# A change to a kernel

A Trainium2 kernel in raw Bass. Each change is traced through the code before it is run; then its result is given, and at the end why.

## The inputs

The reference program's inputs, by name, type and shape:

~~~text
L0_attn_x: float32 [1, 2048, 128]
L0_attn_W_q: float32 [128, 1024]
L0_attn_W_k: float32 [128, 1024]
L0_attn_W_v: float32 [128, 1024]
L0_attn_W_o: float32 [1024, 128]
L0_ffn_router_w: float32 [8, 128]
L0_ffn_expert_bias: float32 [8]
L0_ffn_w1: float32 [8, 256, 128]
L0_ffn_w3: float32 [8, 256, 128]
L0_ffn_w2: float32 [8, 128, 256]
L0_ffn_sw1: float32 [2, 256, 128]
L0_ffn_sw3: float32 [2, 256, 128]
L0_ffn_sw2: float32 [2, 128, 256]
L1_attn_A_log: float32 [128, 16]
L1_attn_W_delta: float32 [128, 128]
L1_attn_W_B: float32 [128, 16]
L1_attn_W_C: float32 [128, 16]
L1_attn_ln_gamma: float32 [128]
L1_attn_ln_beta: float32 [128]
L1_attn_W_ctx: float32 [128, 128]
L1_attn_context_scale: float32 []
L1_attn_W_imp: float32 [128, 128]
L1_ffn_Wr: float32 [128, 8]
L1_ffn_W1: float32 [8, 128, 512]
L1_ffn_b1: float32 [8, 512]
L1_ffn_W2: float32 [8, 512, 128]
L1_ffn_b2: float32 [8, 128]
~~~

## The kernel

This version passes the check below. Parts that the changes do not touch are left out, as marked.

~~~python
from contextlib import ExitStack
import concourse.bass as bass
from concourse import mybir
P = 128
D = 128
T = 2048
NT = T // P
GT = 4
G = GT * P
NG = NT // GT
H, DK = 16, 64
NP = H // 2
# ... lines 13 to 17 left out
NF = FF // P
# ... lines 19 to 34 left out
def use_of(slot, job, last=NT):
    b = bank_of(job)
    mine = [j for j in JOBS if bank_of(j) == b]
    first = [j for j in mine if j in STAGE1]
    if isinstance(slot, int) and slot == 0:
        return first.index(job) + 1
    if isinstance(slot, int) and slot == last:
# ... lines 42 to 44 left out
class Steps:
    def __init__(self, eng, sem, base=0):
        self.eng, self.sem, self.base, self.n = eng, sem, base, 0
    def mark(self, ins):
        ins.then_inc(self.sem, 1)
        self.n += 1
    def wait(self):
        self.eng.wait_ge(self.sem, self.base + self.n)
def sandwich(nc, a, out):
    with ExitStack() as ctx:
        def sb(name, shape, dt=F32):
            return ctx.enter_context(nc.sbuf_tensor(name, shape, dt))
        def sem(name):
            return ctx.enter_context(nc.semaphore(name))
        bank = [ctx.enter_context(nc.psum_tensor(f"bank{i}", [P, G], F32)) for i in range(8)]
        ident = sb("ident", [P, P])
        mask = sb("mask", [P, G])
        rank = sb("rank", [P, NT, E0])
        select = sb("select", [96, 2 * NS, P], BF16)
        neg_half = sb("neg_half", [P, NT])
# ... lines 65 to 67 left out
        xn = sb("xn", [P, NT, D])
        xT = sb("xT", [P, T])
# ... lines 70 to 77 left out
        r_val = sb("r_val", [P, GT, D])
        r_new = sb("r_new", [P, GT, D])
        m_stats = sb("m_stats", [P, GT, 6])
        m_mv = sb("m_mv", [P, GT, 2])
        m_var = sb("m_var", [P, GT])
        m_rstd = sb("m_rstd", [P, GT])
        Wq = sb("Wq", [P, H * DK])
        Wk = sb("Wk", [P, H * DK])
        Wv = sb("Wv", [P, H * DK])
# ... lines 87 to 91 left out
        bias = sb("bias", [P, NT, E0])
# ... lines 93 to 101 left out
        W_ctx = sb("W_ctx", [P, D])
        negA = sb("negA", [P, NS])
        expA = sb("expA", [P, NS])
        gamma = sb("gamma", [P, 1])
        beta = sb("beta", [P, 1])
        ctx_scale = sb("ctx_scale", [P, 1])
        state = sb("state", [P, NS])
# ... lines 109 to 115 stand in the diff
        Wr = sb("Wr", [P, E1])
        b1s = sb("b1s", [P, 2, NF])
        b2s = sb("b2s", [1, 2 * D])
        pooled = sb("pooled", [P, 2])
        pool_part = sb("pool_part", [P, NG])
        lg = sb("lg", [1, 8])
# ... lines 122 to 127 left out
        arena = attention_only.enter_context(nc.sbuf_tensor("arena", [P, ARENA], F32))
# ... lines 129 to 154 left out
        sil = xn[:, GT:3 * GT, :].rearrange("p (m k) d -> p m (k d)", m=2)
        acc = xn[:, 3 * GT:, :]
# ... lines 157 to 166 left out
        y_n, z_T, ctx_v = [arena[:, i * 2 * G:(i + 1) * 2 * G].rearrange("p (b t) -> p b t", b=2)
                           for i in range(3)]
        B_bank = (0, 1, 6, 7)
        delta_g = part(G)
        at[0] = 0
        w1s = part(2 * FF).rearrange("p (k f) -> p k f", k=2)
        w2s = part(2 * FF).rearrange("p (k d) -> p k d", k=2)
        w2w = part(2 * FF).rearrange("p (v d) -> p v d", v=2 * NF)
        hg = [part(G) for _ in range(2 * NF)]
        b2c = part(G).rearrange("p (k d) -> p k d", k=GT)
# ... lines 177 to 183 stand in the diff
        wr_in = sem("wr_in")
        const_set = sem("const_set")
        n_step = sem("n_step")
        n_var_ready = sem("n_var_ready")
        n_rstd_ready = sem("n_rstd_ready")
        xn_ready = sem("xn_ready")
        xT_filled = sem("xT_filled")
        xT_ready = sem("xT_ready")
# ... lines 192 to 200 left out
        m_var_ready = sem("m_var_ready")
        m_rstd_ready = sem("m_rstd_ready")
# ... lines 203 to 234 left out
        yT_ready = sem("yT_ready")
        ytok_filled = sem("ytok_filled")
        yn_ready = sem("yn_ready")
        zT_filled = sem("zT_filled")
        zT_ready = sem("zT_ready")
        ctx_filled = sem("ctx_filled")
# ... lines 241 to 246 stand in the diff
        pick_step = sem("pick_step")
        idx_ready = sem("idx_ready")
        dif_ready = sem("dif_ready")
        dexp_ready = sem("dexp_ready")
        wrow_ready = sem("wrow_ready")
# ... lines 252 to 259 left out
        ff_step = sem("ff_step")
        x_final = sem("x_final")
        out_done = sem("out_done")
        block = ctx.enter_context(nc.Block())
        x_dram = a["x"].rearrange("(t p) d -> p t d", p=P)
# ... lines 265 to 278 stand in the diff
            sp.dma_start(rank[:], a["rank"]).then_inc(moe_in, 16)
            sp.dma_start(w1T[:, 0:E0], a["w1T"]).then_inc(moe_in, 16)
            sp.dma_start(w1T[:, E0:], a["sw1T"]).then_inc(moe_in, 16)
            sp.dma_start(w3T[:, 0:E0], a["w3T"]).then_inc(moe_in, 16)
            sp.dma_start(w3T[:, E0:], a["sw3T"]).then_inc(moe_in, 16)
            sp.dma_start(w2T[:, 0:E0], a["w2T"]).then_inc(moe_in, 16)
            sp.dma_start(w2T[:, E0:], a["sw2T"]).then_inc(moe_in, 16)
            sp.dma_start(select[:], a["select"]).then_inc(ssm_in, 16)
            sp.dma_start(W_delta[:], a["W_delta"]).then_inc(ssm_in, 16)
            for c in range(3):
                sp.dma_start(W_BC3[:, 32 * c:32 * c + NS], a["W_B"]).then_inc(ssm_in, 16)
                sp.dma_start(W_BC3[:, 32 * c + NS:32 * c + 32], a["W_C"]).then_inc(ssm_in, 16)
            sp.dma_start(W_ctx[:], a["W_ctx"]).then_inc(ssm_in, 16)
            sp.dma_start(expA[:], a["A_log"]).then_inc(ssm_in, 16)
            sp.dma_start(gamma[:], a["gamma"]).then_inc(ssm_in, 16)
            sp.dma_start(beta[:], a["beta"]).then_inc(ssm_in, 16)
            sp.dma_start(ctx_scale[:], a["ctx_scale"]).then_inc(ssm_in, 16)
            sp.dma_start(Wr[:], a["Wr"]).then_inc(wr_in, 16)
            sp.wait_ge(idx_ready, 1)
            for k in range(2):
                e = sp.value_load(idx8[0:1, k:k + 1], min_val=0, max_val=E1 - 1)
                sp.dma_start(w1s[:, k, :], a["W1"][bass.ds(e, 1)].rearrange("a p f -> p (a f)")).then_inc(w1_in, 16)
                sp.dma_start(b1s[:, k, :], a["b1"][bass.ds(e, 1)].rearrange("a p f -> p (a f)")).then_inc(w1_in, 16)
                sp.dma_start(w2s[:, k, :], a["W2"][bass.ds(e, 1)].rearrange("a p f -> p (a f)")).then_inc(w2_in, 16)
                sp.dma_start(b2s[0:1, k * D:(k + 1) * D], a["b2"][bass.ds(e, 1), :]).then_inc(w2_in, 16)
            for g in range(NG):
                sp.wait_ge(x_final, g + 1)
                sp.dma_start(out_dram[:, GT * g:GT * g + GT, :], x[:, GT * g:GT * g + GT, :]).then_inc(out_done, 16)
            sp.wait_ge(out_done, 16 * NG)
        @block.gpsimd
        def _(pool):
            pool.memset(neg_half[:], -0.5).then_inc(const_set, 1)
# ... lines 311 to 319 left out
            for g in range(NG):
                t = slice(GT * g, GT * g + GT)
                pool.wait_ge(n_var_ready, g + 1)
                pool.tensor_tensor(n_rstd[:, t], n_var[:, t], neg_half[:, 0:GT], ALU.pow).then_inc(n_rstd_ready, 1)
            def result_rstd(n, cols):
                pool.wait_ge(r_var_ready, n + 1)
                pool.tensor_tensor(r_rstd[:, 0:cols], r_var[:, 0:cols], neg_half[:, 0:cols],
                                   ALU.pow).then_inc(r_rstd_ready, 1)
            def next_rstd(n, cols):
                pool.wait_ge(m_var_ready, n + 1)
                pool.tensor_tensor(m_rstd[:, 0:cols], m_var[:, 0:cols], neg_half[:, 0:cols],
                                   ALU.pow).then_inc(m_rstd_ready, 1)
            with pool.Fori(0, NT) as t:
                result_rstd(t, 1)
                next_rstd(t, 1)
# ... lines 335 to 339 left out
            for e in range(E0 + NSH):
                lower_part(e)
                if e == 2:
                    pool.wait_ge(gate_dif, 1)
                    pool.tensor_tensor(gate[:, 1, :], euler[:], gate[:, 0, :], ALU.pow).then_inc(gate_exp, 1)
            with pool.Fori(0, NG) as g:
                result_rstd(g + NT, GT)
                next_rstd(g + NT, GT)
            for g in range(NG):
                pool.wait_ge(delta_ready, g + 1)
                pool.tensor_tensor(dx[:, g * G:(g + 1) * G], delta[:, g * G:(g + 1) * G], xT[:, g * G:(g + 1) * G],
                                   ALU.mult).then_inc(dx_ready, 1)
            def state_group(g):
                for n in range(NS):
                    step = g * NS + n
                    pool.wait_ge(scan_done, step + 1)
                    pool.tensor_tensor(state[:, n:n + 1], hs[:, n % RS, G - 1:G], ones[:, 0:1],
                                       ALU.mult).then_inc(state_saved, 1)
                    pool.wait_ge(C_copied_out, step + 1)
                    if not (isinstance(step, int) and step < RS):
                        pool.wait_ge(yacc_done, step - (RS - 1))
                    pool.tensor_tensor(hc[:, n % RS, :], hs[:, n % RS, :], c_sb[:, n % RS, :],
                                       ALU.mult).then_inc(hc_done, 1)
            pool.wait_ge(state_zeroed, 1)
            state_group(0)
            with pool.Fori(1, NG) as g:
                state_group(g)
# ... lines 367 to 375 stand in the diff
            pool.tensor_tensor(dif[:, 1:2], euler[0:1, 0:1], dif[:, 0:1], ALU.pow).then_inc(dexp_ready, 1)
            with pool.Fori(0, NG) as g:
# ... lines 378 to 385 stand in the diff
                    else:
                        pe.wait_ge(xn_row_ready, GT * (g + 1))
                    if n >= 2:
                        pe.wait_ge(xT_ready, n - 1)
                    for k in range(GT):
                        last = pe.transpose(bank[6 + g % 2][:, k * P:(k + 1) * P], xn[:, GT * g + k, :], ident[:])
                    last.then_inc(xT_filled, 1)
                    if after and g:
# ... lines 394 to 401 stand in the diff
                    n = use_of(s, job)
                    if not (isinstance(n, int) and n == 1):
                        pe.wait_ge(drained[bank_of(job)], n - 1)
                def copied(slot, job):
                    pe.wait_ge(drained[bank_of(job)], use_of(slot, job))
# ... lines 407 to 455 left out
                def turn(job, src):
                    for i in range(4):
                        p = 4 * int(job[-1]) + i
                        ins = pe.transpose(bank[bank_of(job)][:, i * P:(i + 1) * P], src[:, p * P:(p + 1) * P], ident[:])
                    done(job, ins)
                if not first:
                    w_job(0)
                    w_job(1)
                    if not last:
                        if not inter:
                            pe.wait_ge(xT_ready, NG)
                        state_update(bank[6], k_tok, k_tok, S_updated)
# ... lines 468 to 474 stand in the diff
                    for n in range(4):
                        bank_free(f"b{n}")
                        if n < 3:
# ... lines 478 to 483 stand in the diff
                    bank_free("wt0")
                    turn("wt0", w_T)
# ... lines 486 to 491 stand in the diff
                                                start=True, stop=True))
                if not first:
                    for n in range(2):
                        job = f"o{n}"
                        bank_free(job)
# ... lines 497 to 533 left out
                if not first:
                    bank_free("y")
                    copied(s, "o0")
                    copied(s, "o1")
                    if not inter:
                        pe.wait_ge(wo_in, 16)
                    for p in range(NP):
                        ins = pe.matmul(bank[bank_of("y")][:, 0:D], o_T[:, p * P:(p + 1) * P], Wo[:, p, :],
# ... lines 542 to 547 stand in the diff
                    attention_slot(i * 2 + (2 + u), u)
            attention_slot(NT, 0, last=True)
            def logits(g):
                pe.wait_ge(xT_ready, NG + g + 1)
                for t in range(GT * g, GT * g + GT):
                    ins = pe.matmul(bank[5][:, t * E0:(t + 1) * E0], xT[:, t * P:(t + 1) * P], routerT[:],
# ... lines 554 to 560 stand in the diff
                pe.wait_ge(hid_ready, g * 20 + (2 * e + 2))
                if isinstance(g, int) and g == 0 and e == 1:
                    pe.wait_ge(route_step, 1)
                if e <= E0 and not (isinstance(g, int) and g == 0 and j < 2):
                    pe.wait_ge(acc_done, g * (E0 + 1) + (j if j == 0 else j - 1))
                for k in range(GT):
# ... lines 567 to 571 left out
            def next_transposes(n):
                pe.wait_ge(xn_ready, n + (1 - NG))
                for k in range(GT):
                    ins = pe.transpose(bank[6][:, k * P:(k + 1) * P], xn[:, k, :], ident[:])
                ins.then_inc(xT_filled, 1)
            def expert_group(g):
                first = isinstance(g, int)
# ... lines 579 to 608 left out
            for g in range(NG):
                pe.wait_ge(xT_ready, 2 * NG + g + 1 if g < 2 else 3 * NG)
                pe.matmul(bank[g][0:96, :], W_BC3[:], xT[:, g * G:(g + 1) * G], start=True, stop=True)
                pe.matmul(bank[4 + g][:], W_delta[:], xT[:, g * G:(g + 1) * G], start=True,
                          stop=True).then_inc(zbc_filled, 1)
            def y_sum(g, n):
                pe.wait_ge(hc_done, g * NS + (n + 1))
                if n == 0 and not isinstance(g, int):
                    pe.wait_ge(yT_ready, g)
                pe.matmul(bank[5][:], ident[:], hc[:, n % RS, :], start=(n == 0), stop=(n == NS - 1),
                          skip_group_check=True).then_inc(yacc_done, 1)
            def state_group(g):
                first = isinstance(g, int)
# ... lines 622 to 643 left out
            def tail_in(g):
                pe.wait_ge(yT_ready, g + 1)
                if g >= 2:
                    pe.wait_ge(yn_ready, g - 1)
                for k in range(GT):
                    ins = pe.transpose(bank[g % 2][:, k * P:(k + 1) * P], y_T[:, g * G + k * P:g * G + (k + 1) * P],
                                       ident[:])
# ... lines 651 to 679 stand in the diff
            pe.wait_ge(wrow_ready, 1)
            pe.wait_ge(w2_in, 64)
            pe.matmul(bank[1][:, 0:2], ones[0:1, :], wrow[:], start=True, stop=True)
            pe.matmul(bank[1][:, P:3 * P], ones[0:1, :], b2s[:], start=True, stop=True).then_inc(wb_filled, 1)
            pe.wait_ge(w1_in, 64)
            pe.wait_ge(wb_ready, 1)
            with pe.Fori(0, NG) as g:
# ... lines 687 to 694 left out
                for v in range(2 * NF):
                    pe.wait_ge(gelu_done, g * (2 * NF) + v + 1)
                    pe.matmul(bank[v % 4][:], w1s[:, v // NF, (v % NF) * P:(v % NF + 1) * P],
                              xT[:, bass.ds(g * G, G)], start=True, stop=True).then_inc(hf_filled, 1)
                    if v >= 2:
                        out_part(v - 2)
                out_part(2 * NF - 2)
# ... lines 702 to 714 stand in the diff
                now = odd
                def copy(job, dst):
                    act.wait_ge(filled[bank_of(job)], use_of(s, job))
                    act.activation(dst, bank[bank_of(job)][:], ACT.Copy).then_inc(drained[bank_of(job)], 1)
                def copy_padded(job):
                    act.wait_ge(filled[bank_of(job)], use_of(s, job))
                    p = slice(4 * int(job[-1]), 4 * int(job[-1]) + 4)
                    for r in range(2):
                        half = slice(DK * r, DK * r + DK)
                        ins = act.activation(q_pad[now][half, p, r, :],
                                             bank[bank_of(job)][half, :].rearrange("p (n t) -> p n t", n=4), ACT.Copy)
# ... lines 726 to 737 left out
                if not last:
                    copy("v0", v_tok[now][:, 0:G])
                    copy("v1", v_tok[now][:, G:2 * G])
                    if not (isinstance(s, int) and s == NT - 1):
                        tile_input(s + 1, 1 - odd)
                if not first:
                    copy("o0", o_T[:, 0:G])
                    copy("o1", o_T[:, G:2 * G])
                if not last:
                    copy("kt0", k_tok[:, 0:G])
                    copy("kt1", k_tok[:, G:2 * G])
# ... lines 749 to 754 stand in the diff
                    attention_slot(i * 2 + (2 + u), u)
# ... lines 756 to 762 stand in the diff
                dst = xT[:, g * G:(g + 1) * G] if isinstance(g, int) else xT[:, bass.ds(g * G, G)]
                act.activation(dst, bank[6][:], ACT.Copy).then_inc(xT_ready, 1)
            def expert_group(g):
                for e in range(E0 + NSH):
                    for m in range(2):
                        act.wait_ge(ab_filled, g * 20 + (2 * e + m + 1))
                        if not (isinstance(g, int) and e == 0):
                            act.wait_ge(hid_ready, g * 20 + (2 * e + m - 1))
                        act.activation(sil[:, m, :], bank[2 * m][:], ACT.Silu).then_inc(sil_ready, 1)
                    if e == 8 and not isinstance(g, int):
# ... lines 773 to 783 left out
            for g in range(NG):
                act.wait_ge(z_step, g + 1)
                act.activation(soft[:, g * G:(g + 1) * G], soft[:, g * G:(g + 1) * G], ACT.Exp,
                               scale=-1.0).then_inc(z_step, 1)
            for g in range(NG):
                act.wait_ge(z_step, NG + g + 1)
                act.activation(soft[:, g * G:(g + 1) * G], soft[:, g * G:(g + 1) * G], ACT.Ln,
                               bias=1.0).then_inc(zlog_ready, 1)
            def y_copy(g):
                act.wait_ge(yacc_done, g * NS + NS)
                act.activation(wait_slot[:], neg_half[:, 0:1], ACT.Copy)
                dst = y_T[:, g * G:(g + 1) * G] if isinstance(g, int) else y_T[:, bass.ds(g * G, G)]
                act.activation(dst, bank[5][:], ACT.Copy).then_inc(yT_ready, 1)
            act.wait_ge(delta_ready, NG)
            def state_group(g):
                first = isinstance(g, int)
                for n in range(NS):
                    step = g * NS + n
                    if n == 0:
                        if not first:
                            act.wait_ge(decay_ready, g * NS)
                            act.activation(wait_slot[:], neg_half[:, 0:1], ACT.Copy)
                        act.activation(delta_g, delta[:, bass.ds(g * G, G)], ACT.Copy).then_inc(delta_copied, 1)
# ... lines 807 to 810 left out
                    act.activation(c_sb[:, n % RS, :], bank[2][:], ACT.Copy).then_inc(C_copied_out, 1)
                    if not (first and n < 2):
                        act.wait_ge(scan_done, step - 1)
                    act.activation(bank[3 + n % 2][:], delta_g, ACT.Exp,
                                   scale=negA[:, n:n + 1]).then_inc(decay_ready, 1)
                    if n == LAG and not first:
                        y_copy(g - 1)
            state_group(0)
# ... lines 819 to 841 stand in the diff
                    act.wait_ge(hf_filled, g * (2 * NF) + (v + 1))
                    act.wait_ge(yv_done, g * (2 * NF) + v + 1)
                    act.activation(hg[v], bank[v % 4][:], ACT.Gelu,
                                   bias=b1s[:, v // NF, v % NF:v % NF + 1]).then_inc(gelu_done, 1)
        @block.vector
        def _(dve):
            n_steps = Steps(dve, n_step)
            def normalise(g):
                dve.wait_ge(n_rstd_ready, g + 1)
                for k in range(GT):
                    t = GT * g + k
                    ins = dve.tensor_scalar(xn[:, t, :], x[:, t, :], n_mv[:, t, 0:1], n_rstd[:, t:t + 1],
                                            ALU.subtract, ALU.mult)
                ins.then_inc(xn_ready, 1)
            for g in range(NG):
# ... lines 857 to 859 left out
                n_steps.mark(ins)
                n_steps.wait()
                for k in range(GT):
                    ins = dve.bn_aggr(n_mv[:, GT * g + k, :], n_stats[:, GT * g + k, :])
                n_steps.mark(ins)
# ... lines 865 to 872 stand in the diff
                for k, src in enumerate(srcs):
                    ins = dve.bn_stats(stats[:, k, :], src)
                steps.mark(ins)
                steps.wait()
                dve.memset(var[:, 0:k_all], 0.0)
                for k in range(k_all):
                    ins = dve.bn_aggr(mv[:, k, :], stats[:, k, :])
                steps.mark(ins)
                steps.wait()
                dve.tensor_scalar(var[:, 0:k_all], mv[:, 0:k_all, 1], EPS, None, ALU.add).then_inc(var_ready, 1)
            def scaled(dsts, srcs, mv, rstd):
                for k, (dst, src) in enumerate(zip(dsts, srcs)):
                    ins = dve.tensor_scalar(dst, src, mv[:, k, 0:1], rstd[:, k:k + 1], ALU.subtract, ALU.mult)
                return ins
            def result_stats(steps, srcs):
                row_stats(steps, srcs, r_stats, r_mv, r_var, r_var_ready)
            def next_stats(steps, cols):
                row_stats(steps, [r_new[:, k, :] for k in range(cols)], m_stats, m_mv, m_var, m_var_ready)
            dve.wait_ge(const_in, 32)
            def attention_slot(s, first=False, last=False):
                def masked(job, dst):
                    dve.wait_ge(filled[bank_of(job)], use_of(s, job))
                    dve.tensor_tensor(dst, bank[bank_of(job)][:], mask[:], ALU.mult)\
                       .then_inc(drained[bank_of(job)], 1)
                if not first and not last:
                    dve.wait_ge(S_updated, s)
                    dve.tensor_copy(S_sb, bank[6][:]).then_inc(S_copied, 1)
# ... lines 900 to 908 left out
                if not first:
# ... lines 910 to 914 left out
                    dve.tensor_scalar(r_val[:, 0, :], y, r_mv[:, 0, 0:1], r_rstd[:, 0:1], ALU.subtract, ALU.mult)\
                       .then_inc(drained[bank_of("y")], 1)
                    dve.wait_ge(drained[bank_of("y")], use_of(s, "y"))
                    row = x[:, s - 1, :] if isinstance(s, int) else x[:, bass.ds(s - 1, 1), :].rearrange("p a d -> p (a d)")
                    steps.mark(dve.tensor_tensor(r_new[:, 0, :], row, r_val[:, 0, :], ALU.add))
                    steps.wait()
                    dve.tensor_scalar(row, r_new[:, 0, :], 1.0, None, ALU.mult)
                    next_stats(steps, 1)
                    dve.wait_ge(m_rstd_ready, s)
                    row_n = xn[:, s - 1, :] if isinstance(s, int) else xn[:, bass.ds(s - 1, 1), :].rearrange("p a d -> p (a d)")
                    scaled([row_n], [r_new[:, 0, :]], m_mv, m_rstd).then_inc(xn_row_ready, 1)
# ... lines 926 to 937 left out
            def split_x(g):
                cols = slice(g * G, (g + 1) * G)
                x_steps.mark(dve.tensor_copy(xT_hi[:, cols], xT[:, cols]))
                x_steps.wait()
                dve.tensor_tensor(xT_lo[:, cols], xT[:, cols], xT_hi[:, cols].bitcast(F32), ALU.subtract)\
                   .then_inc(x_split_ready, 1)
            x_steps = Steps(dve, x_split_step)
            dve.wait_ge(xT_ready, 2 * NG)
            route = Steps(dve, route_step)
            def step(ins):
                route.mark(ins)
# ... lines 949 to 951 left out
            def route_choice(c):
                if c == 0:
                    dve.wait_ge(logit_filled, NG)
                    step(dve.tensor_tensor(logit[:], bank[5][:, 0:NT * E0].rearrange("p (t e) -> p t e", t=NT),
                                           bias[:], ALU.add))
                step(dve.tensor_reduce(top[:, c, :], logit[:], AX.X, ALU.max))
                step(dve.tensor_tensor(hit[:], logit[:], wide(top[:, c, :]), ALU.is_equal))
                step(dve.tensor_tensor(hit[:], hit[:], rank[:], ALU.mult))
                step(dve.tensor_reduce(place[:, c, :], hit[:], AX.X, ALU.min))
                step(dve.tensor_tensor(pick[:, c], rank[:], wide(place[:, c, :]), ALU.is_equal))
                if c == 0:
                    step(dve.scalar_tensor_tensor(out=logit[:], in0=pick[:, 0], scalar=-3e38, in1=logit[:],
                                                  op0=ALU.mult, op1=ALU.add))
                else:
                    dve.tensor_tensor(gate[:, 0, :], top[:, 1, :], top[:, 0, :], ALU.subtract).then_inc(gate_dif, 1)
            def route_weights():
                dve.wait_ge(gate_exp, 1)
                step(dve.tensor_scalar(gate[:, 2, :], gate[:, 1, :], 1.0, None, ALU.add))
                step(dve.reciprocal(gate[:, 2, :], gate[:, 2, :]))
                step(dve.tensor_tensor(gate[:, 3, :], gate[:, 1, :], gate[:, 2, :], ALU.mult))
                step(dve.tensor_tensor(pick[:, 0], pick[:, 0], wide(gate[:, 2, :]), ALU.mult))
                step(dve.tensor_tensor(pick[:, 1], pick[:, 1], wide(gate[:, 3, :]), ALU.mult))
                step(dve.tensor_tensor(combine[:], pick[:, 0], pick[:, 1], ALU.add))
            def new_rows(steps, g, srcs, n_result):
                rows = x[:, g * GT:(g + 1) * GT, :] if isinstance(g, int) else x[:, bass.ds(g * GT, GT), :]
                dve.wait_ge(r_rstd_ready, n_result)
                steps.mark(scaled([r_val[:, k, :] for k in range(GT)], srcs, r_mv, r_rstd))
                steps.wait()
                steps.mark(dve.tensor_tensor(r_new[:], rows, r_val[:], ALU.add))
                steps.wait()
                return dve.tensor_scalar(rows, r_new[:], 1.0, None, ALU.mult)
            moe_rows = [moe_out[:, k, :] for k in range(GT)]
            def add_expert(g, e):
# ... lines 985 to 987 left out
                if not (isinstance(g, int) and g == 0 and e == 0):
                    dve.wait_ge(acc_done, g * (E0 + 1) + j)
                if e < E0:
                    for k in range(GT):
                        w = combine[:, bass.ds(g * GT + k, 1), e:e + 1].rearrange("p a b -> p (a b)")
                        if e == 0:
                            ins = dve.tensor_scalar(acc[:, k, :], b[:, k * P:(k + 1) * P], w, None, ALU.mult)
                        else:
                            ins = dve.scalar_tensor_tensor(out=acc[:, k, :], in0=b[:, k * P:(k + 1) * P], scalar=w,
                                                           in1=acc[:, k, :], op0=ALU.mult, op1=ALU.add)
                else:
                    ins = dve.tensor_tensor(moe_out[:], b[:].rearrange("p (k d) -> p k d", k=GT), acc[:], ALU.add)
                ins.then_inc(acc_done, 1)
            def next_xn(g):
                dve.wait_ge(m_rstd_ready, g + (NT + 1))
                if not isinstance(g, int):
                    dve.wait_ge(xT_filled, g + 2 * NG)
                scaled([xn[:, k, :] for k in range(GT)], [r_new[:, k, :] for k in range(GT)], m_mv, m_rstd)\
                    .then_inc(xn_ready, 1)
            def expert_group(g):
                first = isinstance(g, int)
                steps = None if first else Steps(dve, moe_step, (g - 1) * 6)
                for e in range(E0 + NSH):
                    for m in range(2):
# ... lines 1012 to 1014 left out
                        dve.tensor_tensor(hid[:, e % 2, m, :], bank[2 * m + 1][:], sil[:, m, :], ALU.mult)\
# ... lines 1016 to 1028 left out
                    if not first:
# ... lines 1030 to 1036 left out
                        elif e == 4:
                            next_stats(steps, GT)
# ... lines 1039 to 1051 left out
            next_stats(last_steps, GT)
            dve.wait_ge(xT_filled, 3 * NG - 1)
            next_xn(NG - 1)
            dve.wait_ge(expA_ready, 1)
            dve.tensor_scalar(negA[:], expA[:], -1.0, None, ALU.mult).then_inc(negA_ready, 1)
            head = Steps(dve, head_step)
            for g in range(NG):
                cols = slice(g * G, (g + 1) * G)
                dve.wait_ge(zbc_filled, g + 1)
                head.mark(dve.tensor_copy(bc[:, cols], bank[g][0:96, :]))
                head.wait()
                head.mark(dve.tensor_tensor(bc_rest, bank[g][0:96, :], bc[:, cols], ALU.subtract))
                head.wait()
                head.mark(dve.tensor_copy(bc_mid[:], bc_rest))
# ... lines 1066 to 1069 left out
            for g in range(NG):
                cols = slice(g * G, (g + 1) * G)
                dve.wait_ge(zlog_ready, g + 1)
                dve.scalar_tensor_tensor(out=delta[:, cols], in0=bank[4 + g][:], scalar=0.0, in1=soft[:, cols],
                                         op0=ALU.max, op1=ALU.add).then_inc(delta_ready, 1)
            dve.wait_ge(state_zeroed, 1)
            def state_group(g):
                first = isinstance(g, int)
                def drive_n(n):
# ... lines 1079 to 1083 left out
                    dve.tensor_tensor(drive[:, n % RS, :], dx[:, bass.ds(g * G, G)], bank[B_bank[n % RS]][:],
                                      ALU.mult).then_inc(drive_done, 1)
                drive_n(0)
                for n in range(NS):
# ... lines 1088 to 1095 left out
                    dve.tensor_tensor_scan(hs[:, n % RS, :], bank[3 + n % 2][:], drive[:, n % RS, :],
                                           state[:, n:n + 1], ALU.mult, ALU.add).then_inc(scan_done, 1)
            state_group(0)
            with dve.Fori(1, NG) as g:
                state_group(g)
            tail = Steps(dve, tail_step)
            def ctx_rows(g):
# ... lines 1103 to 1133 stand in the diff
            dve.wait_ge(xT_ready, 4 * NG)
            pick_steps = Steps(dve, pick_step)
            def pick_do(ins):
                pick_steps.mark(ins)
                pick_steps.wait()
            pick_do(dve.tensor_reduce(pooled[:, 0:1], pool_part[:], AX.X, ALU.add))
            dve.tensor_scalar(pooled[:, 1:2], pooled[:, 0:1], 1.0 / T, None, ALU.mult).then_inc(pooled_ready, 1)
# ... lines 1141 to 1146 left out
            pick_do(dve.tensor_scalar(dif[:, 2:3], dif[:, 1:2], 1.0, None, ALU.add))
            pick_do(dve.reciprocal(wrow[:, 0:1], dif[:, 2:3]))
            dve.tensor_tensor(wrow[:, 1:2], dif[:, 1:2], wrow[:, 0:1], ALU.mult).then_inc(wrow_ready, 1)
# ... lines 1150 to 1152 left out
            for k in range(2):
                dve.tensor_scalar(w2w[:, NF * k:NF * k + NF, :].rearrange("p v d -> p (v d)"), w2s[:, k, :],
                                  wts[:, k:k + 1], None, ALU.mult)
            pick_do(dve.tensor_scalar(b2c[:, 0, :], bank[1][:, P:2 * P], wts[:, 0:1], None, ALU.mult))
            pick_do(dve.scalar_tensor_tensor(out=b2c[:, 0, :], in0=bank[1][:, 2 * P:3 * P], scalar=wts[:, 1:2],
                                             in1=b2c[:, 0, :], op0=ALU.mult, op1=ALU.add))
# ... lines 1159 to 1162 left out
            with dve.Fori(0, NG) as g:
                dve.wait_ge(yv_done, g * (2 * NF) + (4 * NF - 1) + 1)
                dve.tensor_tensor(f_val, bank[4][:].rearrange("p (k d) -> p k d", k=GT), b2c, ALU.add)\
# ... lines 1166 to 1171 left out
                steps.mark(scaled([r_val[:, k, :] for k in range(GT)], f_rows, r_mv, r_rstd))
                steps.wait()
                rows = x[:, bass.ds(g * GT, GT), :]
                dve.tensor_tensor(rows, rows, r_val[:], ALU.add).then_inc(x_final, 1)
                dve.wait_ge(x_final, g + 1)
def kernel(**inputs):
# ... lines 1178 to 1187 left out
    arrays = {
        "x": i["L0_attn_x"].reshape(T, D),
        "ident": np.eye(P, dtype=np.float32),
        "mask": np.tile(later, (1, GT)),
        "W_q": i["L0_attn_W_q"], "W_k": i["L0_attn_W_k"], "W_v": i["L0_attn_W_v"], "W_o": i["L0_attn_W_o"],
        "routerT": i["L0_ffn_router_w"].T,
        "bias": np.broadcast_to(i["L0_ffn_expert_bias"], (P, NT, E0)),
# ... lines 1195 to 1201 left out
        "W_ctx": i["L1_attn_W_ctx"], "A_log": i["L1_attn_A_log"],
        "gamma": i["L1_attn_ln_gamma"].reshape(D, 1), "beta": i["L1_attn_ln_beta"].reshape(D, 1),
        "ctx_scale": np.broadcast_to(i["L1_attn_context_scale"].reshape(1, 1), (P, 1)),
# ... lines 1205 to 1217 left out
~~~

## The check

Each version is built for the chip and then run in the instruction-level simulator with its race detector on. The run must end, and the outputs must be finite and agree with the reference within bounds. A version can fail by a data race, a semaphore race, a deadlock, NaN or inf, wrong values, a read of memory that it has not written, or a refusal by the build. The simulator fills memory that was never written with NaN and refuses most reads of bytes that still belong to an earlier tile.

## Change 1, to the kernel above

~~~diff
--- before.py
+++ after.py
@@ -109,7 +109,8 @@
         y_stats = sb("y_stats", [P, GT, 6])
         y_mv = sb("y_mv", [P, GT, 2])
         y_var = sb("y_var", [P, GT])
-        y_rstd = sb("y_rstd", [P, GT])
+        y_rstd, y_bias = sb("y_rstd", [P, NG, GT]), sb("y_bias", [P, NG, GT])
+        t_rstd, t_bias = sb("t_rstd", [P, NG, GT]), sb("t_bias", [P, NG, GT])
         wait_slot = sb("wait_slot", [P, 1])
         bc = sb("bc", [96, T], BF16)
         bc_mid = sb("bc_mid", [96, G], BF16)
@@ -177,7 +178,7 @@
         f_val = part(G).rearrange("p (k d) -> p k d", k=GT)
         x_in = [sem(f"x_in{g}") for g in range(NG)]
         const_in = sem("const_in")
-        qkv_in = sem("qkv_in")
+        wq_in, wk_in, wv_in = sem("wq_in"), sem("wk_in"), sem("wv_in")
         wo_in = sem("wo_in")
         moe_in = sem("moe_in")
         ssm_in = sem("ssm_in")
@@ -241,6 +242,7 @@
         ctx_drained = sem("ctx_drained")
         tail_step = sem("tail_step")
         y_var_ready, y_rstd_ready = sem("y_var_ready"), sem("y_rstd_ready")
+        y_bias_ready, t_bias_ready = sem("y_bias_ready"), sem("t_bias_ready")
         r_scaled = sem("r_scaled")
         pooled_ready = sem("pooled_ready")
         lg_filled = sem("lg_filled")
@@ -265,14 +267,16 @@
         out_dram = out.rearrange("a (t p) d -> p (a t) d", p=P)
         @block.sync
         def _(sp):
-            for g in range(NG):
+            def load_x(g):
                 sp.dma_start(x[:, GT * g:GT * g + GT, :], x_dram[:, GT * g:GT * g + GT, :]).then_inc(x_in[g], 16)
-                if g == 0:
-                    sp.dma_start(ident[:], a["ident"]).then_inc(const_in, 16)
-                    sp.dma_start(mask[:], a["mask"]).then_inc(const_in, 16)
-            sp.dma_start(Wq[:], a["W_q"]).then_inc(qkv_in, 16)
-            sp.dma_start(Wk[:], a["W_k"]).then_inc(qkv_in, 16)
-            sp.dma_start(Wv[:], a["W_v"]).then_inc(qkv_in, 16)
+            load_x(0)
+            sp.dma_start(ident[:], a["ident"]).then_inc(const_in, 16)
+            sp.dma_start(Wq[:], a["W_q"]).then_inc(wq_in, 16)
+            sp.dma_start(Wk[:], a["W_k"]).then_inc(wk_in, 16)
+            sp.dma_start(Wv[:], a["W_v"]).then_inc(wv_in, 16)
+            sp.dma_start(mask[:], a["mask"]).then_inc(const_in, 16)
+            for g in range(1, NG):
+                load_x(g)
             sp.dma_start(Wo[:], a["W_o"].rearrange("(n p) d -> p n d", p=P)).then_inc(wo_in, 16)
             sp.dma_start(routerT[:], a["routerT"]).then_inc(moe_in, 16)
             sp.dma_start(bias[:], a["bias"]).then_inc(moe_in, 16)
@@ -367,9 +371,10 @@
             for i in range(NG + 2):
                 if i < NG:
                     pool.wait_ge(y_var_ready, i + 1)
-                    pool.tensor_tensor(y_rstd[:], y_var[:], neg_half[:, 0:GT], ALU.pow).then_inc(y_rstd_ready, 1)
+                    pool.tensor_tensor(y_rstd[:, i, :], y_var[:], neg_half[:, 0:GT], ALU.pow).then_inc(y_rstd_ready, 1)
                 if i >= 2:
-                    next_rstd(NT + NG + i - 2, GT)
+                    pool.wait_ge(m_var_ready, NT + NG + i - 1)
+                    pool.tensor_tensor(t_rstd[:, i - 2, :], m_var[:], neg_half[:, 0:GT], ALU.pow).then_inc(m_rstd_ready, 1)
                 if 1 <= i <= NG:
                     result_rstd(NT + NG + i - 1, GT)
             pool.wait_ge(dif_ready, 1)
@@ -378,8 +383,8 @@
                 result_rstd(g + (NT + 2 * NG), GT)
         @block.tensor
         def _(pe):
-            def input_transposes(layer, after=None):
-                for g in range(NG):
+            def input_transposes(layer, groups, after=None):
+                for g in groups:
                     n = NG * layer + g
                     if layer == 0:
                         pe.wait_ge(xn_ready, g + 1)
@@ -394,8 +399,8 @@
                         after(g - 1)
                 if after:
                     after(NG - 1)
-            pe.wait_ge(const_in, 32)
-            input_transposes(0)
+            pe.wait_ge(const_in, 16)
+            input_transposes(0, [0])
             def attention_slot(s, odd, first=False, last=False, inter=True):
                 now, old = odd, 1 - odd
                 def bank_free(job):
@@ -468,7 +473,7 @@
                 if not last:
                     pe.wait_ge(xt_ready, s + 1)
                     if first:
-                        pe.wait_ge(qkv_in, 48)
+                        pe.wait_ge(wq_in, 16)
                     projection("q0", Wq)
                     projection("q1", Wq)
                 if not first:
@@ -478,6 +483,8 @@
                             copied(s, f"w{n // 2}")
                         scores(f"b{n}", w_T, q_pad[old])
                 if not last:
+                    if first:
+                        pe.wait_ge(wk_in, 16)
                     projection("k0", Wk)
                     projection("k1", Wk)
                 if not first:
@@ -486,6 +493,8 @@
                     bank_free("wt1")
                     turn("wt1", w_T)
                 if not last:
+                    if first:
+                        pe.wait_ge(wv_in, 16)
                     for n in range(2):
                         bank_free(f"v{n}")
                         done(f"v{n}", pe.matmul(bank[bank_of(f"v{n}")][:], xt[now], Wv[:, n * G:(n + 1) * G],
@@ -542,6 +551,7 @@
                                         start=(p == 0), stop=(p == NP - 1))
                     done("y", ins)
             attention_slot(0, 0, first=True)
+            input_transposes(0, range(1, NG))
             attention_slot(1, 1, inter=False)
             with pe.Fori(0, (NT - 2) // 2) as i:
                 for u in range(2):
@@ -554,7 +564,7 @@
                                     start=True, stop=True)
                 ins.then_inc(logit_filled, 1)
             pe.wait_ge(moe_in, 16 * 9)
-            input_transposes(1, logits)
+            input_transposes(1, range(NG), logits)
             def expert_out(g, e):
                 j = min(e, E0)
                 b = bank[4 + j % 2]
@@ -651,29 +661,33 @@
                 ins.then_inc(ytok_filled, 1)
             tail_in(0)
             tail_in(1)
-            for g in range(NG):
-                pe.wait_ge(yn_ready, g + 1)
-                if g >= 2:
-                    pe.wait_ge(zT_ready, g - 1)
-                for k in range(GT):
-                    ins = pe.transpose(bank[2 + g % 2][:, k * P:(k + 1) * P], y_n[:, g % 2, k * P:(k + 1) * P], ident[:])
-                ins.then_inc(zT_filled, 1)
-                if g + 2 < NG:
-                    tail_in(g + 2)
-                pe.wait_ge(zT_ready, g + 1)
-                if g >= 2:
-                    pe.wait_ge(ctx_drained, g - 1)
-                for k in range(GT):
-                    ins = pe.matmul(bank[6 + g % 2][:, k * P:(k + 1) * P], z_T[:, g % 2, k * P:(k + 1) * P], W_ctx[:],
-                                    start=True, stop=True)
-                ins.then_inc(ctx_filled, 1)
-            for g in range(NG):
-                pe.wait_ge(xn_ready, 2 * NG + g + 1)
-                if g >= 2:
-                    pe.wait_ge(xT_ready, 3 * NG + g - 1)
-                for k in range(GT):
-                    ins = pe.transpose(bank[4 + g % 2][:, k * P:(k + 1) * P], xn[:, GT * g + k, :], ident[:])
-                ins.then_inc(xT_filled, 1)
+            for i in range(NG + 2):
+                if i < NG:
+                    pe.wait_ge(yn_ready, i + 1)
+                    if i >= 2:
+                        pe.wait_ge(zT_ready, i - 1)
+                    for k in range(GT):
+                        ins = pe.transpose(bank[2 + i % 2][:, k * P:(k + 1) * P], y_n[:, i % 2, k * P:(k + 1) * P],
+                                           ident[:])
+                    ins.then_inc(zT_filled, 1)
+                if i + 2 < NG:
+                    tail_in(i + 2)
+                if i >= 2:
+                    o = i - 2
+                    pe.wait_ge(xn_ready, 2 * NG + o + 1)
+                    if o >= 2:
+                        pe.wait_ge(xT_ready, 3 * NG + o - 1)
+                    for k in range(GT):
+                        ins = pe.transpose(bank[4 + o % 2][:, k * P:(k + 1) * P], xn[:, GT * o + k, :], ident[:])
+                    ins.then_inc(xT_filled, 1)
+                if i < NG:
+                    pe.wait_ge(zT_ready, i + 1)
+                    if i >= 2:
+                        pe.wait_ge(ctx_drained, i - 1)
+                    for k in range(GT):
+                        ins = pe.matmul(bank[6 + i % 2][:, k * P:(k + 1) * P], z_T[:, i % 2, k * P:(k + 1) * P],
+                                        W_ctx[:], start=True, stop=True)
+                    ins.then_inc(ctx_filled, 1)
             pe.wait_ge(wr_in, 16)
             pe.wait_ge(pooled_ready, 1)
             pe.matmul(bank[0][0:1, 0:E1], pooled[:, 1:2], Wr[:], start=True, stop=True).then_inc(lg_filled, 1)
@@ -702,13 +716,13 @@
                 out_part(2 * NF - 1)
         @block.scalar
         def _(act):
-            def input_copies(layer):
-                for g in range(NG):
+            def input_copies(layer, groups):
+                for g in groups:
                     act.wait_ge(xT_filled, NG * layer + g + 1)
                     act.activation(xT[:, g * G:(g + 1) * G], bank[6 + g % 2][:], ACT.Copy).then_inc(xT_ready, 1)
-            input_copies(0)
+            input_copies(0, [0])
             def tile_input(s, odd):
-                act.wait_ge(xT_ready, NG)
+                act.wait_ge(xT_ready, 1 if isinstance(s, int) and s < GT else NG)
                 act.activation(xt[odd], xT[:, s * P:(s + 1) * P] if isinstance(s, int) else xT[:, bass.ds(s * P, P)],
                                ACT.Copy).then_inc(xt_ready, 1)
             def attention_slot(s, odd, first=False, last=False):
@@ -749,6 +763,7 @@
             act.wait_ge(pad_zeroed, 2)
             tile_input(0, 0)
             attention_slot(0, 0, first=True)
+            input_copies(0, range(1, NG))
             attention_slot(1, 1)
             with act.Fori(0, (NT - 2) // 2 - 1) as i:
                 for u in range(2):
@@ -756,7 +771,7 @@
             attention_slot(NT - 2, 0)
             attention_slot(NT - 1, 1)
             attention_slot(NT, 0, last=True)
-            input_copies(1)
+            input_copies(1, range(NG))
             def next_copy(g):
                 act.wait_ge(xT_filled, g + (2 * NG + 1))
                 act.activation(wait_slot[:], neg_half[:, 0:1], ACT.Copy)
@@ -819,23 +834,39 @@
             with act.Fori(1, NG) as g:
                 state_group(g)
             y_copy(NG - 1)
-            for g in range(NG + 1):
-                if g < NG:
-                    act.wait_ge(zT_filled, g + 1)
-                    if g >= 2:
-                        act.wait_ge(ctx_filled, g - 1)
-                    act.activation(z_T[:, g % 2, :], bank[2 + g % 2][:], ACT.Identity, scale=gamma[:, 0:1],
+            def normed(dst, src, scale, bias):
+                for k in range(GT):
+                    ins = act.activation(dst(k), src(k), ACT.Identity, scale=scale[:, k:k + 1], bias=bias[:, k:k + 1])
+                return ins
+            for i in range(NG + 3):
+                if 1 <= i <= NG:
+                    o = i - 1
+                    act.wait_ge(ctx_filled, i)
+                    if i >= 3:
+                        act.wait_ge(r_scaled, i - 2)
+                    act.activation(ctx_v[:, o % 2, :], bank[6 + o % 2][:], ACT.Copy,
+                                   scale=ctx_scale[:, 0:1]).then_inc(ctx_drained, 1)
+                if i < NG:
+                    act.wait_ge(y_bias_ready, i + 1)
+                    if i >= 2:
+                        act.wait_ge(zT_filled, i - 1)
+                    normed(lambda k: y_n[:, i % 2, k * P:(k + 1) * P], lambda k: bank[i % 2][:, k * P:(k + 1) * P],
+                           y_rstd[:, i], y_bias[:, i]).then_inc(yn_ready, 1)
+                if 2 <= i < NG + 2:
+                    act.wait_ge(t_bias_ready, i - 1)
+                    normed(lambda k: xn[:, GT * (i - 2) + k, :], lambda k: x[:, GT * (i - 2) + k, :],
+                           t_rstd[:, i - 2], t_bias[:, i - 2]).then_inc(xn_ready, 1)
+                if i < NG:
+                    act.wait_ge(zT_filled, i + 1)
+                    if i >= 2:
+                        act.wait_ge(ctx_filled, i - 1)
+                    act.activation(z_T[:, i % 2, :], bank[2 + i % 2][:], ACT.Identity, scale=gamma[:, 0:1],
                                    bias=beta[:, 0:1]).then_inc(zT_ready, 1)
-                if g:
-                    act.wait_ge(ctx_filled, g)
-                    if g >= 3:
-                        act.wait_ge(r_scaled, g - 2)
-                    act.activation(ctx_v[:, (g - 1) % 2, :], bank[6 + (g - 1) % 2][:], ACT.Copy,
-                                   scale=ctx_scale[:, 0:1]).then_inc(ctx_drained, 1)
-            for g in range(NG):
-                act.wait_ge(xT_filled, 3 * NG + g + 1)
-                act.activation(xT[:, g * G:(g + 1) * G], bank[4 + g % 2][:], ACT.Copy,
-                               accum_out=pool_part[:, g:g + 1]).then_inc(xT_ready, 1)
+                if i >= 3:
+                    o = i - 3
+                    act.wait_ge(xT_filled, 3 * NG + o + 1)
+                    act.activation(xT[:, o * G:(o + 1) * G], bank[4 + o % 2][:], ACT.Copy,
+                                   accum_out=pool_part[:, o:o + 1]).then_inc(xT_ready, 1)
             act.wait_ge(w1_in, 64)
             with act.Fori(0, NG) as g:
                 for v in range(2 * NF):
@@ -865,8 +896,8 @@
                 n_steps.wait()
                 dve.tensor_scalar(n_var[:, GT * g:GT * g + GT], n_mv[:, GT * g:GT * g + GT, 1],
                                   EPS, None, ALU.add).then_inc(n_var_ready, 1)
-                if g:
-                    normalise(g - 1)
+                if g != 1:
+                    normalise(max(g - 1, 0))
             normalise(NG - 1)
             def row_stats(steps, srcs, stats, mv, var, var_ready):
                 k_all = len(srcs)
@@ -1103,31 +1134,29 @@
                 return [ctx_v[:, g % 2, k * P:(k + 1) * P] for k in range(GT)]
             def y_rows(g):
                 return [bank[g % 2][:, k * P:(k + 1) * P] for k in range(GT)]
+            def bias_of(out, mv, rstd):
+                return dve.scalar_tensor_tensor(out=out, in0=mv[:, :, 0], scalar=-1.0, in1=rstd,
+                                                op0=ALU.mult, op1=ALU.mult)
             for i in range(NG + 2):
                 if i < NG:
                     dve.wait_ge(ytok_filled, i + 1)
                     row_stats(tail, y_rows(i), y_stats, y_mv, y_var, y_var_ready)
                 if i >= 2:
                     o = i - 2
+                    rows = x[:, o * GT:(o + 1) * GT, :]
                     dve.wait_ge(r_rstd_ready, NT + NG + o + 1)
                     ins = scaled([r_val[:, k, :] for k in range(GT)], ctx_rows(o), r_mv, r_rstd)
                     ins.then_inc(r_scaled, 1)
                     dve.wait_ge(r_scaled, o + 1)
-                    tail.mark(dve.tensor_tensor(r_new[:], x[:, o * GT:(o + 1) * GT, :], r_val[:], ALU.add))
+                    tail.mark(dve.tensor_tensor(rows, rows, r_val[:], ALU.add))
                     tail.wait()
-                    dve.tensor_copy(x[:, o * GT:(o + 1) * GT, :], r_new[:])
-                    next_stats(tail, GT)
+                    row_stats(tail, [rows[:, k, :] for k in range(GT)], m_stats, m_mv, m_var, m_var_ready)
                 if i < NG:
                     dve.wait_ge(y_rstd_ready, i + 1)
-                    if i >= 2:
-                        dve.wait_ge(zT_filled, i - 1)
-                    scaled([y_n[:, i % 2, k * P:(k + 1) * P] for k in range(GT)], y_rows(i), y_mv, y_rstd)\
-                        .then_inc(yn_ready, 1)
+                    bias_of(y_bias[:, i, :], y_mv, y_rstd[:, i, :]).then_inc(y_bias_ready, 1)
                 if i >= 2:
-                    o = i - 2
                     dve.wait_ge(m_rstd_ready, NT + NG + o + 1)
-                    scaled([xn[:, o * GT + k, :] for k in range(GT)], [r_new[:, k, :] for k in range(GT)],
-                           m_mv, m_rstd).then_inc(xn_ready, 1)
+                    bias_of(t_bias[:, o, :], m_mv, t_rstd[:, o, :]).then_inc(t_bias_ready, 1)
                 if 1 <= i <= NG:
                     dve.wait_ge(ctx_drained, i)
                     result_stats(tail, ctx_rows(i - 1))
~~~

### Trace

1. The diff in order.
 - Buffers: `y_rstd` grows to [P, NG, GT]; `y_bias`, `t_rstd`, `t_bias` are new.
 - Semaphores: `qkv_in` splits into `wq_in`, `wk_in`, `wv_in`; `y_bias_ready`, `t_bias_ready` are new.
 - SP: load order becomes x0, ident, Wq, Wk, Wv, mask, x1..x3; ident and mask still both increment `const_in`.
 - Pool tail: writes `y_rstd[:, i, :]` and `t_rstd[:, i-2, :]`.
 - PE: `const_in` wait 32 becomes 16; layer-0 transposes run for group 0, then groups 1..3 after slot 0 (banks 7, 6, 7); Wq/Wk/Wv waits are separate.
 - PE tail: two loops merged over i = 0..5, banks 0 to 7.
 - ACT: copies split the same way, `tile_input` waits 1 for int s < 4; the tail takes over both normalisations.
 - DVE: `normalise` order changes; tail adds the residual in place in x and computes biases.

2. DVE `if g != 1: normalise(max(g - 1, 0))`. g=0 gives 0, g=1 none, g=2 gives 1, g=3 gives 2, then `normalise(NG - 1)` gives 3. Each group is normalised once, so `xn_ready` still ends at 4. At g=0 the wait is `n_rstd_ready` 1, supplied by Pool from `n_var_ready` 1, already issued. This closes.

3. Do weight waits cover their readers? Slot 0 waits `wq_in` 16 before q0, `wk_in` 16 before k0, `wv_in` 16 before v0. Each has exactly one DMA adding 16, so a full count names one transfer. Closed.

4. Which transfer meets `pe.wait_ge(const_in, 16)`? SP issues `sp.dma_start(ident[:], a["ident"]).then_inc(const_in, 16)` and later `sp.dma_start(mask[:], a["mask"]).then_inc(const_in, 16)`. Between them stand only three weight DMA issues; no SP wait separates them. The semaphore totals 32.
 Before the change every printed waiter wanted 32, the total, so the mixture of increments did not matter. PE now accepts 16. That can be 16 from ident, 16 from mask, or for example 9 of ident's engines plus 7 of mask's. The Trainium skill's DMA page states that completion is not FIFO per issuing engine and that two DMAs in flight sharing one semaphore can satisfy a wait before the first has landed. The same SP queue is therefore no order.
 Does another PE wait cover ident before the first transpose? `input_transposes(0, [0])` waits `xn_ready` 1, which comes from x group 0, `n_var` and `n_rstd`; nothing printed on that chain concerns ident. DVE waits `const_in` 32 only after all its normalise calls, after `xn_ready` 1 was raised. So `pe.transpose(bank[6]..., xn..., ident[:])` can read ident with its write unordered. The suspicion stands: a wait that different increments can meet.

5. Are other partial-count waits similar? `moe_in` is waited at 16 * 9: routerT, bias, rank and six weights make 9, the total. `w1_in` and `w2_in` are waited at 64, four DMAs each, the total. x groups use `x_in[g]`, one each. Only `const_in` is taken below its total.

6. Layer-0 split. ACT `input_copies(0, [0])` gives `xT_ready` 1. `tile_input(0)` and `tile_input(1)` read columns 0..255 of group 0, so 1 suffices; s=2 and 3 likewise stay below column 512. Later loop slots wait NG = 4, raised by then. PE after slot 0: g=1 has n=1 and no `xT_ready` wait, g=2 waits 1, g=3 waits 2. ACT copies groups 1..3 after its slot 0, whose PE jobs are all ahead of the transposes, so no cycle forms. Slot 1 on PE waits `xT_ready` NG before `state_update(bank[6])`. Whether a slot-0 job lives in bank 7 depends on `bank_of`, which is left out; not guessed at.

7. xn rows overwritten too early? DVE first writes `xn[:, 0, :]` in slot 1 after y, which PE computes after the group 1..3 transposes. Closed by PE program order plus `filled`.

8. Tail, i=0: DVE row stats of bank 0, Pool `y_rstd_ready` 1, DVE `y_bias_ready` 1, ACT writes y_n[0] and raises `yn_ready` 1, PE transposes to bank 2, `zT_filled` 1, ACT z_T, `zT_ready` 1, PE fills bank 6, `ctx_filled` 1. `tail_in(2)` needs `yn_ready` 1 before refilling bank 0, after ACT's read; DVE's earlier stats read precedes `y_bias_ready`. Closed.

9. Tail, i=2: ACT drains ctx 2, waits `y_bias_ready` 3, writes y_n[0] after `zT_filled` 1, then waits `t_bias_ready` 1. DVE i=2 waits `r_rstd_ready` NT+NG+1 from Pool i=1, adds into x, makes m stats; Pool i=2 does y_rstd, then t_rstd; DVE issues y_bias, then t_bias. ACT raises `xn_ready` 2*NG+1 before it waits `zT_filled` 3. PE i=2 issues its y_n transposes before waiting for that xn group. No cycle.
 Last trips: i=4, 5 on PE transpose o=2, 3, waiting `xT_ready` 3*NG+1 and +2, raised by ACT at i=3, 4. ACT i=6 copies o=3. The counts end at 4*NG. Closed.

10. Writers and overlaps. `rows` is added in place, then `tail.wait()` covers the stats read; ACT reads x only after `t_bias_ready`, behind that wait. `m_var` is rewritten after `m_rstd_ready` was waited. Bank 5 for o=1 is used at i=3, after `tail_in(3)` waited `yT_ready` 4, past ACT's `y_copy`. Bank 4's last scan reader precedes the last hc, which PE consumed. The biases are [P, 1] fp32 SBUF slices, legal for ACTIVATE. The DVE bias instruction has both inputs from partition 0. Lambdas capturing i are called at once.

11. Weighing: the tail restructuring and normalise order close. The one fault followed to failure is step 4, the very first PE wait, present in the program on every schedule because it lies in how increments and threshold are paired. A reader race on ident is its consequence, but the ambiguous wait is met first. The forecast is that a semaphore race on `const_in` is reported; the remaining doubt is whether the checker treats two DMAs of one queue as ordered.

Verdict before the run: it fails with a semaphore race (chance of passing: 12 in 100).

### Result

The version failed with a semaphore race.

~~~text
SemaphoreRace: PE (I-475) waits for semaphore $104 const_in >= 16, which can be met by SP (I-53) (incremented it to 16) and also by SP (I-57) (incremented it to 32): on hardware the wait may pass after either.
~~~

## Trying a fix

Step 4 of the trace found this fault: PE's `const_in >= 16` can be met by SP's increment for `ident` (I-53, to 16) or for `mask` (I-57, to 32). The repair gives `ident` its own semaphore; `const_in` then counts only `mask`, so DVE's threshold falls from 32 to 16.

~~~diff
--- before.py
+++ after.py
@@ -178,5 +178,5 @@
         f_val = part(G).rearrange("p (k d) -> p k d", k=GT)
         x_in = [sem(f"x_in{g}") for g in range(NG)]
-        const_in = sem("const_in")
+        ident_in, const_in = sem("ident_in"), sem("const_in")
         wq_in, wk_in, wv_in = sem("wq_in"), sem("wk_in"), sem("wv_in")
         wo_in = sem("wo_in")
@@ -271,5 +271,5 @@
                 sp.dma_start(x[:, GT * g:GT * g + GT, :], x_dram[:, GT * g:GT * g + GT, :]).then_inc(x_in[g], 16)
             load_x(0)
-            sp.dma_start(ident[:], a["ident"]).then_inc(const_in, 16)
+            sp.dma_start(ident[:], a["ident"]).then_inc(ident_in, 16)
             sp.dma_start(Wq[:], a["W_q"]).then_inc(wq_in, 16)
             sp.dma_start(Wk[:], a["W_k"]).then_inc(wk_in, 16)
@@ -400,5 +400,5 @@
                 if after:
                     after(NG - 1)
-            pe.wait_ge(const_in, 16)
+            pe.wait_ge(ident_in, 16)
             input_transposes(0, [0])
             def attention_slot(s, odd, first=False, last=False, inter=True):
@@ -920,5 +920,5 @@
             def next_stats(steps, cols):
                 row_stats(steps, [r_new[:, k, :] for k in range(cols)], m_stats, m_mv, m_var, m_var_ready)
-            dve.wait_ge(const_in, 32)
+            dve.wait_ge(const_in, 16)
             def attention_slot(s, first=False, last=False):
                 def masked(job, dst):
~~~

Each of the two semaphores now has one DMA adding 16 and one printed waiter for 16, so no other increment can meet either wait. PE reads `ident` and DVE reads `mask`. A left-out waiter for `const_in` at 32 would deadlock. The first fault may also have hidden a clash in bank 7, where the group 1 transposes now follow slot 0, because `bank_of` is left out. One more semaphore is a small cost. Passing is likelier than not. Chance of passing: 77 in 100.

The patched version passed the check.

The run confirms that, with `ident_in` apart from `const_in`, no semaphore race is reported and the left-out lines hold no wait that the new counts break; the patched version was not run on a chip. The patch cures the fault and keeps the early start of PE before `mask` has landed. It adds no wait and gives up no part of the change. The forecast's doubt about bank 7 did not come true in this check.

## Why change 1 failed

The Trainium skill's DMA page gives the rule: completion is not FIFO per issuing engine, and while two DMAs in flight share one semaphore, a count below their joint total does not show that a given one of them has landed. Before the change PE waited for 32, which only both transfers together reach. The printed wait on `xn_ready` follows x, not `ident`, so nothing else printed protected the first transposes. A chip is exposed to that harm too; how often it would occur was not measured.

The trace in hindsight. Step 4 decided the case and holds: it set the PE wait of 16 against a total of 32 and found no printed wait that covers `ident`. The result settles the doubt left in step 11: the checker does not treat two DMAs of one SP queue as ordered for a wait. Step 6 left bank 7 open because `bank_of` is not printed, and step 5 does not reach the waits on `ssm_in`, which are left out. The patched version keeps the tail rewrite and the split input transposes and passed the same check, so both doubts are settled for the simulator.

To carry over. When a change lowers a wait so that an engine can start after the first of several DMAs, sum all increments on that semaphore: if another DMA on it can be in flight before the wait passes, the lower threshold does not identify the first transfer, even when both come from one queue. A further increment is harmless when it is ordered after the wait, or after the increments that the wait counts.
